# A change to a kernel

A Trainium2 kernel in raw Bass. Each change is traced through the code before it is run; then its result is given, and at the end why.

## The inputs

From the reference program:

~~~python
kernel_name = 'mk_perceiver_d1_seqx_r4_2d76fa'
~~~

The reference program's inputs, by name, type and shape:

~~~text
x: float32 [64, 32, 256]
ctx_1024: float32 [64, 257, 256]
L0_xattn_w_q: float32 [256, 1024]
L0_xattn_w_k: float32 [256, 1024]
L0_xattn_w_v: float32 [256, 1024]
L0_xattn_w_o: float32 [1024, 256]
L0_attn_Wq: float32 [256, 256]
L0_attn_Wk: float32 [256, 256]
L0_attn_Wv: float32 [256, 256]
L0_attn_Wo: float32 [256, 256]
L0_attn_bo: float32 [256]
L0_ffn_w_gate: float32 [704, 256]
L0_ffn_w_up: float32 [704, 256]
L0_ffn_w_down: float32 [256, 704]
~~~

## The kernel

This version passes the check below. Parts that the changes do not touch are left out, as marked.

~~~python
from contextlib import ExitStack
import concourse.bass as bass
from concourse import mybir
P = 128
ALU = mybir.AluOpType
ACT = mybir.ActivationFunctionType
F32 = mybir.dt.float32
U32 = mybir.dt.uint32
AX_X = mybir.AxisListType.X
LN_EPS = 1e-5
MASK_ADD = -10000.0
NEG_HUGE = -3.0e38
# ... lines 13 to 19 left out
        self.eng, self.sem, self.per_tile = eng, sem, per_tile
# ... lines 21 to 34 left out
def perceiver_layer(nc, x, ctx_1024, xw_q, xw_k, xw_v, xw_o, sw_q, sw_k, sw_v, sw_o, sb_o,
                    w_gate, w_up, w_down, out):
    B, SQ, D = x.shape
    SK = ctx_1024.shape[1]
    XI = xw_q.shape[1]
    F = w_gate.shape[0]
    H = 16
    XD, SD = XI // H, D // H
    N = B * SQ
    T = N // P
    BT = P // SQ
    KD = D // P
    XP = XI // P
    FC = -(-F // P)
    FR = F - (FC - 1) * P
    NB, FB = D // QBLK, F // QBLK
# ... lines 51 to 54 left out
    with ExitStack() as ctx:
        def sb(name, shape, dt=F32):
            return ctx.enter_context(nc.sbuf_tensor(name, shape, dt))
        def sem(name):
            return ctx.enter_context(nc.semaphore(name))
        bank = [ctx.enter_context(nc.psum_tensor(f"bank{i}", [P, 512], F32)) for i in range(4)]
# ... lines 61 to 64 left out
        y_scratch = nc.dram_tensor("y_scratch", (N, D), F32, kind="Internal").ap()
# ... lines 66 to 69 left out
        xwo = sb("xwo", [P, XP, D])
        swq, swk, swv, swo = (sb(n, [P, KD, D]) for n in ("swq", "swk", "swv", "swo"))
        bo_rows = sb("bo_rows", [P, D])
        wgT = sb("wgT", [P, KD, F])
        wuT = sb("wuT", [P, KD, F])
        wdT = sb("wdT", [P, FC, D])
# ... lines 76 to 79 left out
        xall = sb("xall", [P, T, D])
# ... lines 81 to 86 left out
        w_gate_at, w_up_at, w_down_at = 0, FC * D, 2 * FC * D
        SLAB = BT * SK * D // P
        with ExitStack() as st1:
            def psb(name, shape, dt=F32):
                return st1.enter_context(nc.sbuf_tensor("x_" + name, shape, dt))
            crows = psb("first_keys", [P, T, D])
            stats, mv = psb("ln_stats", [P, T, 6]), psb("ln_mv", [P, T, 2])
            ve, rstd = psb("ln_ve", [P, T]), psb("ln_rstd", [P, T])
            xn, c_now = psb("xn", [P, D]), psb("c_now", [P, D])
            xcT = psb("xcT", [P, 2 * KD, P])
            qT = psb("qT", [P, XP, P])
            kb = psb("k_blocks", [P, XP, BT, 2, SQ])
# ... lines 99 to 102 left out
            oT = psb("oT", [P, XP, P])
            slab = psb("ctx_slab", [P, SLAB])
            wk_abs = psb("wk_abs", [P, KD, XI])
            ones = psb("ones", [P, 2])
            pair_rows = psb("pair_rows", [P, 2])
            q_red, q_top = psb("q_red", [P, XP]), psb("q_top", [P, XP])
# ... lines 109 to 111 left out
            reach = psb("reach", [P, XP])
# ... lines 113 to 118 left out
            s_zeroed, s_blank = sem("pads_zeroed"), sem("k_blocks_zeroed")
            s_w = sem("ffn_weights_loaded")
            s_x = [sem(f"x_part{i}_loaded") for i in range(len(PARTS))]
            s_c = [sem(f"keys_part{i}_loaded") for i in range(len(PARTS))]
            s_qw, s_kw, s_vw, s_ow = sem("wq_loaded"), sem("wk_loaded"), sem("wv_loaded"), sem("wo_loaded")
            s_load = sem("later_weights_loaded")
            s_ln, s_ve, s_rstd = sem("ln_steps"), sem("ln_var_ready"), sem("ln_rstd_ready")
            s_xn = sem("xn_ready")
            s_t, s_tc = sem("xc_turned"), sem("xcT_ready")
            s_q, s_qc = sem("q_projected"), sem("qT_ready")
            s_cn = sem("c_now_ready")
            s_k, s_kc, s_kca = sem("k_projected"), sem("k_blocks_dve_ready"), sem("k_blocks_act_ready")
            s_v, s_vc = sem("v_projected"), sem("v_ready")
            s_s, s_sh, s_e, s_p = sem("scores"), sem("shifted"), sem("exp_ready"), sem("probsT_ready")
            s_o, s_oc = sem("out_ready"), sem("oT_ready")
            s_y, s_x1 = sem("y_projected"), sem("x1_ready")
            s_sl, s_slu, s_qu = sem("slab_loaded"), sem("slab_watched"), sem("queries_watched")
# ... lines 136 to 141 stand in the diff
            ctx_heads = ctx_1024.rearrange("(t f) s d -> f s t d", f=BT)
            ctx_slabs = ctx_1024.rearrange("b s d -> (b s d)").rearrange("(t p n) -> p t n", t=T, p=P)
            with nc.Block() as block:
                @block.sync
                def _(sp):
                    def load_rows(part):
                        t0, t1 = PARTS[part]
                        sp.dma_start(xall[:, t0:t1, :], x_dram[:, t0:t1, :]).then_inc(s_x[part], 16)
                        for f in range(BT):
                            sp.dma_start(crows[f * SQ:(f + 1) * SQ, t0:t1, :],
                                         ctx_heads[f, 0:SQ, t0:t1, :]).then_inc(s_c[part], 16)
                    def load_weight(dst, w, done):
                        sp.dma_start(dst[:], w.rearrange("(c p) n -> p c n", p=P)).then_inc(done, 16)
                    def load_slab(t):
                        sp.dma_start(slab[:], ctx_slabs[:, bass.ds(t, 1), :].rearrange("p o n -> p (o n)"))\
                            .then_inc(s_sl, 16)
                    load_rows(0)
# ... lines 159 to 166 left out
                    for at, w in ((w_gate_at, w_gate), (w_up_at, w_up)):
                        dst = w_raw[:, at:at + FC * D].rearrange("p (c d) -> p c d", c=FC)
# ... lines 169 to 181 left out
                def _(pool):
                    def masks():
                        nc.gpsimd.memset(ones[:], 1.0)
# ... lines 185 to 194 left out
                    def blanks():
# ... lines 196 to 198 left out
                        nc.gpsimd.memset(w_raw[FR:P, w_gate_at + (FC - 1) * D:w_gate_at + FC * D], 0.0)
                        nc.gpsimd.memset(w_raw[FR:P, w_up_at + (FC - 1) * D:w_up_at + FC * D], 0.0)\
# ... lines 201 to 232 left out
                def _(pe):
                    def turn(t):
                        pe.wait_ge(s_xn, t + 1)
                        pe.wait_ge(s_cn, t + 1)
                        for k in range(KD):
                            nc.tensor.transpose(bank[1][:, k * P:(k + 1) * P], xn[:, k * P:(k + 1) * P], ident[:])
                        for k in range(KD):
                            last = nc.tensor.transpose(bank[1][:, (KD + k) * P:(KD + k + 1) * P],
                                                       c_now[:, k * P:(k + 1) * P], ident[:])
                        last.then_inc(s_t, 1)
                    def project_q(t):
                        if not (isinstance(t, int) and t == 0):
                            pe.wait_ge(s_x1, t)
                        for j in range(XP):
# ... lines 247 to 251 left out
                    def project_k(t):
                        pe.wait_ge(s_tc, t + 1)
                        for j in range(XP):
                            for k in range(KD):
                                last = nc.tensor.matmul(bank[2 + j // 4][:, (j % 4) * P:(j % 4 + 1) * P],
# ... lines 257 to 259 left out
                    def scores(t):
# ... lines 261 to 263 left out
                        for j in range(XP):
                            for b in range(BT):
                                last = nc.tensor.matmul(bank[0][b * SQ:(b + 1) * SQ, j * 2 * SQ:(j + 1) * 2 * SQ],
# ... lines 267 to 279 left out
                    def weigh(t):
                        pe.wait_ge(s_p, t + 1)
                        pe.wait_ge(s_vc, t + 1)
                        for h in range(H):
                            j, half = h // 2, (h % 2) * XD
                            last = nc.tensor.matmul(bank45[half:half + XD, j // 4, (j % 4) * P:(j % 4 + 1) * P],
                                                    v[:, h * XD:(h + 1) * XD], pT[:, h, :],
                                                    start=True, stop=True, tile_position=(0, half))
                        last.then_inc(s_o, 1)
                    def output(t):
                        pe.wait_ge(s_oc, t + 1)
                        for j in range(XP):
                            last = nc.tensor.matmul(bank67[:, 0, 0:D], oT[:, j, :], xwo[:, j, :],
                                                    start=(j == 0), stop=(j == XP - 1))
                        last.then_inc(s_y, 1)
                    pe.wait_ge(s_const_ready, 1)
                    turn(0)
                    pe.wait_ge(s_kw, 16)
# ... lines 298 to 306 stand in the diff
                        project_k(t + 1)
                        project_q(t + 1)
                        weigh(t)
                        scores(t + 1)
                        project_v(t + 1, t + 1)
                        turn(t + 2)
                        output(t)
                    project_k(T - 1)
                    project_q(T - 1)
                    weigh(T - 2)
                    scores(T - 1)
# ... lines 318 to 334 stand in the diff
                        return src.rearrange("p (k n) -> p k n", n=P)
                    def copy_xc(t):
                        act.wait_ge(s_t, t + 1)
                        nc.scalar.copy(xcT[:], turned(bank[1][:])).then_inc(s_tc, 1)
                    def copy_q(t):
                        act.wait_ge(s_q, t + 1)
                        act.wait_ge(s_qu, t + 1)
                        nc.scalar.copy(qT[:].rearrange("p (a j) n -> p a (j n)", a=2), bank67[:]).then_inc(s_qc, 1)
                    def exp(t):
                        act.wait_ge(s_sh, t + 1)
                        nc.scalar.activation(pr[:], pr[:], ACT.Exp).then_inc(s_e, 1)
                    def copy_v(t):
                        act.wait_ge(s_v, t + 1)
                        nc.scalar.copy(v[:].rearrange("p (a n) -> p a n", a=2), bank45[:]).then_inc(s_vc, 1)
                    def copy_o(t):
                        act.wait_ge(s_o, t + 1)
                        nc.scalar.copy(oT[:].rearrange("p (a j) n -> p a (j n)", a=2), bank45[:]).then_inc(s_oc, 1)
                    def copy_keys(t):
                        nc.scalar.copy(c_now[:], crows[:, bass.ds(t, 1), :].rearrange("p o d -> p (o d)"))\
                            .then_inc(s_cn, 1)
                    def spread_k(t):
                        act.wait_ge(s_k, t + 1)
                        for i in range(2):
                            rows = slice(i * XD, (i + 1) * XD)
                            last = nc.scalar.copy(kb[rows, 4:8, :, i, :].rearrange("p j b k -> p (j b) k"),
                                                  bank[3][rows, :].rearrange("p (n k) -> p n k", k=SQ))
                        last.then_inc(s_kca, 1)
# ... lines 362 to 366 left out
                    spread_k(0)
# ... lines 368 to 372 left out
                    for t in (0, 1):
                        copy_keys(t + 2)
                        spread_k(t + 1)
# ... lines 376 to 381 left out
                    with act.Fori(2, T - 2) as t:
                        copy_keys(t + 2)
                        spread_k(t + 1)
# ... lines 385 to 389 left out
                    spread_k(T - 1)
# ... lines 391 to 396 left out
                def _(dve):
                    def tile_of(buf, t):
                        return buf[:, bass.ds(t, 1), :].rearrange("p o d -> p (o d)")
                    def normalise(t):
                        nc.vector.tensor_scalar(xn[:], tile_of(xall, t), mv[:, bass.ds(t, 1), 0:1].rearrange(
                            "p o e -> p (o e)"), rstd[:, bass.ds(t, 1)], ALU.subtract, ALU.mult).then_inc(s_xn, 1)
                    def spread_k(t):
                        dve.wait_ge(s_k, t + 1)
                        for i in range(2):
                            rows = slice(i * XD, (i + 1) * XD)
                            last = nc.vector.tensor_copy(kb[rows, 0:4, :, i, :].rearrange("p j b k -> p (j b) k"),
                                                         bank[2][rows, :].rearrange("p (n k) -> p n k", k=SQ))
                        last.then_inc(s_kc, 1)
                    def softmax_shift(t):
                        dve.wait_ge(s_s, t + 1)
                        step(nc.vector.scalar_tensor_tensor(
                            out=pr[:], in0=bank[0][:].rearrange("p (h k) -> p h k", h=H), scalar=XD ** -0.5,
                            in1=key_mask[:, 0:SQ].unsqueeze(1).to_broadcast([P, H, SQ]),
                            op0=ALU.mult, op1=ALU.add))
# ... lines 416 to 418 left out
                    def watch_queries(t):
# ... lines 420 to 423 left out
                        step(nc.vector.tensor_tensor(q_top[:], q_top[:], q_red[:], ALU.max))
# ... lines 425 to 432 left out
                    def softmax_divide(t):
                        dve.wait_ge(s_e, t + 1)
                        step(nc.vector.tensor_reduce(psum_[:], pr[:], AX_X, ALU.add))
                        step(nc.vector.reciprocal(pinv[:], psum_[:]))
                        step(nc.vector.tensor_tensor(pr[:], pr[:], pinv[:].unsqueeze(2).to_broadcast([P, H, SQ]),
                                                     ALU.mult))
# ... lines 439 to 443 left out
                    def weight_slice(n):
                        w_step.begin(n)
                        cols = w_raw[:, bass.ds(n * WS, WS)]
                        w_step(nc.vector.tensor_scalar(w_cur[:], cols, 1.0, None, ALU.mult))
# ... lines 448 to 453 left out
                    def add_residual(t):
                        dve.wait_ge(s_y, t + 1)
                        nc.vector.tensor_tensor(tile_of(xall, t), bank67[:, 0, 0:D], tile_of(xall, t),
                                                ALU.add).then_inc(s_x1, 1)
                    def row_statistics(part):
                        t0, t1 = PARTS[part]
                        dve.wait_ge(s_x[part], 16)
                        for t in range(t0, t1):
                            last = nc.vector.bn_stats(stats[:, t, :], xall[:, t, :])
                        start(last)
                        for t in range(t0, t1):
                            last = nc.vector.bn_aggr(mv[:, t, :], stats[:, t, :])
                        start(last)
                        start(nc.vector.tensor_scalar(ve[:, t0:t1], mv[:, t0:t1, 1], LN_EPS, None, ALU.add))
                        dve.sem_inc(s_ve, 1)
                    def tile_step(t, residual, context, rows, spread, slice_):
# ... lines 470 to 481 left out
                        if spread:
                            spread_k(t + 1)
                        if slice_:
                            weight_slice(t - W0)
                        step.end()
                    start = Chain(dve, s_ln, 3 * len(PARTS))
                    step = Chain(dve, s_d, 2 + 1 + 3 + BT)
                    slab_step = Chain(dve, s_dc, 1)
                    w_step = Chain(dve, s_dw, 9)
                    dve.sem_inc(s_x1, 1)
                    dve.sem_inc(s_qu, 1)
                    nc.vector.memset(kb[:], 0.0).then_inc(s_blank, 1)
                    nc.vector.memset(q_top[:], 0.0)
                    start.begin(0)
                    row_statistics(0)
                    dve.wait_ge(s_rstd, 1)
                    normalise(0)
# ... lines 499 to 509 stand in the diff
                    tile_step(1, True, True, True, True, False)
                    row_statistics(2)
                    dve.wait_ge(s_rstd, 3)
                    start.end()
                    dve.wait_ge(s_w, 16 * 5)
                    with dve.Fori(W0, T - 2) as t:
                        tile_step(t, True, True, True, True, True)
                    tile_step(T - 2, True, True, False, True, True)
                    watch_context(T - 2)
                    step.begin(T - 1)
                    softmax_shift(T - 1)
                    softmax_divide(T - 1)
                    turn_probs()
                    add_residual(T - 2)
                    watch_queries(T - 1)
# ... lines 525 to 532 stand in the diff
                    add_residual(T - 1)
                    dve.wait_ge(s_hb, 1)
                    fin(nc.vector.tensor_reduce(tops[0:XP, 1:2], bank[0][0:XP, 0:2], AX_X, ALU.max))
                    dve.sem_inc(s_tops, 1)
                    dve.wait_ge(s_topsall, 1)
                    fin(nc.vector.tensor_scalar(twice[:], tops_all[:, 0:1], tops_all[:, 1:2], 2.0 * XD ** -0.5,
                                                 ALU.mult, ALU.mult))
                    fin(nc.vector.tensor_scalar(needs_all_keys[:], twice[:], SCORE_ROOM, 0.0, ALU.is_le,
                                                 ALU.is_equal))
                    fin.end()
        with ExitStack() as st1:
            def psb(name, shape, dt=F32):
                return st1.enter_context(nc.sbuf_tensor("g_" + name, shape, dt))
            xnT = psb("xnT_all", [P, KD, N])
            stats = psb("ln_stats", [P, T, 6])
            mv = psb("ln_mv", [P, T, 2])
            ve = psb("ln_ve", [P, T])
            rstd = psb("ln_rstd", [P, T])
            xn = psb("ln_xn", [P, 2, D])
# ... lines 552 to 559 left out
            s_x1 = sem("g_x1_ready")
            rows_c = psb("ctx_rows", [P, KC, D])
            ctxT = psb("ctxT", [P, KD, SK])
            qz = psb("q_padded", [P, H, SQ])
            kT = psb("kT", [P, XP, SK])
# ... lines 565 to 570 left out
            oT = psb("oT", [P, XP, SQ])
            y = psb("y", [SQ, D])
# ... lines 573 to 593 left out
            NKV = XP + 2 * KC
# ... lines 595 to 599 left out
            with nc.Block() as block:
# ... lines 601 to 624 left out
                def _(pe):
                    with failed(pe):
                        for t in range(T):
# ... lines 628 to 630 left out
                            for k in range(KD):
                                last = nc.tensor.transpose(bank[t % 2][:, k * P:(k + 1) * P],
# ... lines 633 to 636 left out
                        with pe.Fori(0, B) as b:
# ... lines 638 to 645 left out
                            for j in range(XP):
                                for k in range(KD):
                                    last = nc.tensor.matmul(bank[0][:, j * SQ:(j + 1) * SQ],
# ... lines 649 to 653 left out
                            for n in range(NKV):
                                if n >= 2:
                                    pe.wait_ge(s_kvc, b * NKV + n)
                                for k in range(KD):
                                    if n < XP:
                                        last = nc.tensor.matmul(bank45[:, n % 2, 0:SK], xwk[:, k, n * P:(n + 1) * P],
                                                                ctxT[:, k, :], start=(k == 0), stop=(k == KD - 1))
                                    else:
                                        c, half = divmod(n - XP, 2)
# ... lines 663 to 670 left out
                            def scores(g):
                                for r in range(HG):
                                    h = g * HG + r
                                    last = nc.tensor.matmul(bank[1 + g % 2][r * SQ:(r + 1) * SQ, 0:SK], qz[:, h, :],
# ... lines 675 to 678 left out
                            for g in range(G):
# ... lines 680 to 682 left out
                                for c in range(KC):
                                    m = crows(c)
                                    last = nc.tensor.transpose(bank[3][0:m, c * P:(c + 1) * P],
# ... lines 686 to 700 left out
                            for j in range(XP):
                                last = nc.tensor.matmul(bank67[0:SQ, 1, 0:D], oT[:, j, :], xwo[:, j, :],
                                                        start=(j == 0), stop=(j == XP - 1))
                            last.then_inc(s_y, 1)
                @block.scalar
                def _(act):
                    with failed(act):
                        for t in range(T):
                            act.wait_ge(s_xt, t + 1)
                            nc.scalar.copy(xnT[:, :, t * P:(t + 1) * P],
                                           bank[t % 2][:, 0:KD * P].rearrange("p (k n) -> p k n", k=KD))\
# ... lines 712 to 714 left out
                        with act.Fori(0, B) as b:
                            act.wait_ge(s_ct, b + 2)
                            nc.scalar.copy(ctxT[:], keys[:, :, 0:SK]).then_inc(s_cc, 1)
                            for n in range(NKV):
                                act.wait_ge(s_kv, b * NKV + n + 1)
                                if n < XP:
                                    nc.scalar.copy(kT[:, n, :], bank45[:, n % 2, 0:SK]).then_inc(s_kvc, 1)
                                else:
                                    c, half = divmod(n - XP, 2)
# ... lines 724 to 726 left out
                            for g in range(G):
# ... lines 728 to 732 left out
                                for c in range(KC):
                                    m = crows(c)
                                    last = nc.scalar.copy(pT[0:m, g % 2, c, :], bank[3][0:m, c * P:(c + 1) * P])
                                last.then_inc(s_pc, 1)
                            act.wait_ge(s_o, b + 1)
                            nc.scalar.copy(oT[:], bank67[:, 0, 0:XP * SQ].rearrange("p (j q) -> p j q", j=XP))\
# ... lines 739 to 741 left out
                            nc.scalar.copy(y[:], bank67[0:SQ, 1, 0:D]).then_inc(s_yc, 1)
                @block.vector
                def _(dve):
                    with failed(dve):
# ... lines 746 to 754 left out
                        nc.vector.tensor_scalar(ve[:], mv[:, :, 1], LN_EPS, None, ALU.add).then_inc(s_ve, 1)
                        dve.wait_ge(s_rstd, 1)
                        for t in range(T):
                            if t >= 2:
                                dve.wait_ge(s_xt, t - 1)
                            nc.vector.tensor_scalar(xn[:, t % 2, :], xall[:, t, :], mv[:, t, 0:1], rstd[:, t:t + 1],
                                                    ALU.subtract, ALU.mult).then_inc(s_xn, 1)
# ... lines 762 to 765 left out
                        with dve.Fori(0, B) as b:
                            step.begin(b)
                            dve.wait_ge(s_q, b + 1)
                            for half in range(2):
                                rows = slice(half * XD, (half + 1) * XD)
                                nc.vector.tensor_copy(
                                    qz[rows, :, :].rearrange("p (j o) q -> p o j q", o=2)[:, half],
                                    bank[0][rows, 0:XP * SQ].rearrange("p (j q) -> p j q", j=XP)).then_inc(s_qc, 1)
                            for g in range(G):
                                dve.wait_ge(s_s, b * G + g + 1)
                                step(nc.vector.scalar_tensor_tensor(out=sc[:, g % 2, :], in0=bank[1 + g % 2][:, 0:SK],
                                                                    scalar=XD ** -0.5, in1=key_mask[:],
                                                                    op0=ALU.mult, op1=ALU.add))
# ... lines 779 to 782 left out
                                step(nc.vector.tensor_scalar(sc[:, g % 2, :], sc[:, g % 2, :], einv[:, g:g + 1], None,
                                                             ALU.mult))
# ... lines 785 to 787 left out
                        nc.vector.tensor_tensor(xall[:].rearrange("p t d -> p (t d)"),
                                                xall[:].rearrange("p t d -> p (t d)"),
                                                xnT[:].rearrange("p k n -> p (k n)"), ALU.add).then_inc(s_x1, 1)
                        dve.wait_ge(s_x1, 1)
        with ExitStack() as st2:
            def psb(name, shape, dt=F32):
                return st2.enter_context(nc.sbuf_tensor(name, shape, dt))
            n_stats, n_mv, n_ve, n_rstd = psb("n_stats", [P, T, 6]), psb("n_mv", [P, T, 2]), psb("n_ve", [P, T]), \
                psb("n_rstd", [P, T])
            n_xn = psb("n_xn", [P, D])
# ... lines 798 to 805 left out
            a_o = psb("a_o", [P, D])
            a_oT = psb("a_oT", [P, KD, P])
            a_res = psb("a_res", [P, D])
            f_stats, f_mv, f_ve, f_rstd = psb("f_stats", [P, 6]), psb("f_mv", [P, 4]), psb("f_ve", [P, 1]), \
                psb("f_rstd", [P, 1])
            f_xn = psb("f_xn", [P, D])
            f_pow_x = psb("f_pow_x", [P, D])
# ... lines 813 to 815 left out
            f_xq = psb("f_xq", [P, D])
# ... lines 817 to 820 left out
            f_hq = psb("f_hq", [P, F])
            f_hqT = psb("f_hqT", [P, FC, P])
            f_out = psb("f_out", [P, D])
            s_clear = sem("pads_cleared")
# ... lines 825 to 838 left out
            s_f_hq, s_f_ht, s_f_hc = sem("f_hq_ready"), sem("f_hq_turned"), sem("f_hqT_ready")
            s_f_d, s_f_out, s_stored = sem("f_down"), sem("f_out_ready"), sem("out_stored")
# ... lines 841 to 852 left out
            for at, dst in ((w_gate_at, wgT), (w_up_at, wuT)):
                for k in range(KD):
                    for c0, c1 in ((0, 4), (4, FC)):
                        n = min(c1 * P, F) - c0 * P
                        groups.append(([(at + c * D + k * P, P, min(P, F - c * P), (c - c0) * P)
                                        for c in range(c0, c1)], P, n, dst[:, k, c0 * P:c0 * P + n]))
            for c0 in range(0, FC, 2):
                for rows, cs in ((P, [c for c in (c0, c0 + 1) if F - c * P >= P]),
                                 (FR, [c for c in (c0, c0 + 1) if F - c * P < P])):
                    if cs:
                        groups.append(([(w_down_at + k * F + c * P, rows, P, (i * KD + k) * P)
                                        for i, c in enumerate(cs) for k in range(KD)], rows, len(cs) * D,
                                       wdT[0:rows, cs[0]:cs[-1] + 1, :].rearrange("p c d -> p (c d)")))
            per_step = -(-len(groups) // 3)
            def h_bank(t, half):
                return bank[half][:, :] if isinstance(t, int) and t == T - 2 else bank45[:, half, :]
            with nc.Block() as block:
                @block.sync
                def _(sp):
                    sp.sem_inc(s_stored, 16)
                    with sp.Fori(0, T) as t:
                        sp.wait_ge(s_f_out, t + 2)
                        sp.dma_start(out_dram[:, bass.ds(t, 1), :].rearrange("p o d -> p (o d)"),
                                     f_out[:]).then_inc(s_stored, 16)
                    sp.wait_ge(s_stored, 16 * T + 16)
                @block.gpsimd
                def _(pool):
# ... lines 880 to 887 left out
                    def residual(t):
                        pool.wait_ge(s_x2, t + 1)
                        nc.gpsimd.tensor_tensor(a_res[:], xall[:, bass.ds(t, 1), :].rearrange("p o d -> p (o d)"),
                                                bo_rows[:], ALU.add).then_inc(s_a_res, 1)
                    def step(t, project, attend, norm, gate, down):
                        if norm:
                            root(f_ve, f_rstd, s_f_ve, s_f_rstd, t - 1)
                        if attend:
                            pool.wait_ge(s_clear, 2)
                            residual(t)
                    roots(0)
                    nc.gpsimd.memset(a_v[:], 1.0).then_inc(s_clear, 1)
                    nc.gpsimd.memset(f_hqT[:], 0.0).then_inc(s_clear, 1)
# ... lines 901 to 903 left out
                def _(pe):
# ... lines 905 to 912 left out
                    def scores(t, added):
                        if added is not None:
                            pe.wait_ge(s_f_out, added)
                        pe.wait_ge(s_a_kb, t + 1)
                        pe.wait_ge(s_a_qc, t + 1)
                        for j in range(KD):
                            for b in range(BT):
                                last = nc.tensor.matmul(bank[2][b * SQ:(b + 1) * SQ, j * HT * SQ:(j + 1) * HT * SQ],
# ... lines 921 to 924 left out
                    def turn_h(t):
# ... lines 926 to 930 left out
                        last.then_inc(s_f_ht, 1)
                    def turn_xn(t):
                        pe.wait_ge(s_n_xn, t + 1)
                        for k in range(KD):
                            last = nc.tensor.transpose(bank[0][:, k * P:(k + 1) * P], n_xn[:, k * P:(k + 1) * P],
                                                       ident[:])
                        last.then_inc(s_n_xt, 1)
                    def down_product(t, shifted):
# ... lines 939 to 941 left out
                        else:
                            pe.wait_ge(s_f_out, t + 1)
                        for c in range(FC):
                            last = nc.tensor.matmul(bank[2][:, 0:D], f_hqT[:, c, :], wdT[:, c, :],
                                                    start=(c == 0), stop=(c == FC - 1))
                        last.then_inc(s_f_d, 1)
# ... lines 948 to 967 left out
                    def values(t):
# ... lines 969 to 972 left out
                        for h in range(H):
                            for b in range(BT):
                                rows = slice(b * SQ, (b + 1) * SQ)
                                last = nc.tensor.matmul(bank[1][rows, h * (SD + 1):(h + 1) * (SD + 1)],
# ... lines 977 to 979 left out
                    def project_qk(t):
                        pe.wait_ge(s_n_xc, t + 1)
                        for c, (w, j) in enumerate(((swq, 0), (swq, 1), (swk, 0), (swk, 1))):
                            for k in range(KD):
                                last = nc.tensor.matmul(bank[3][:, c * P:(c + 1) * P], w[:, k, j * P:(j + 1) * P],
                                                        n_xnT[:, k, :], start=(k == 0), stop=(k == KD - 1))
                        last.then_inc(s_a_qk, 1)
                    def project_v(t, hidden):
                        if hidden is not None:
                            pe.wait_ge(s_f_h, hidden)
                        for k in range(KD):
                            last = nc.tensor.matmul(bank67[:, 1, D:2 * D], n_xnT[:, k, :], swv[:, k, :],
                                                    start=(k == 0), stop=(k == KD - 1))
                        last.then_inc(s_a_v, 1)
                    def turn_o(t):
                        pe.wait_ge(s_a_oc, t + 1)
                        for k in range(KD):
                            last = nc.tensor.transpose(bank[0][:, k * P:(k + 1) * P], a_o[:, k * P:(k + 1) * P],
                                                       ident[:])
                        last.then_inc(s_a_ot, 1)
                    def output(t):
                        pe.wait_ge(s_a_otc, t + 1)
                        for k in range(KD):
                            last = nc.tensor.matmul(bank[1][:, 0:D], a_oT[:, k, :], swo[:, k, :],
                                                    start=(k == 0), stop=(k == KD - 1))
                        last.then_inc(s_a_y, 1)
                    def step(t, project, attend, norm, gate, down):
                        if gate:
                            turn_xq(t - 2, attend)
# ... lines 1009 to 1017 stand in the diff
                        if project:
                            turn_xn(t + 1)
                        if gate:
                            gate_up(t - 2, t - 2 if down and not last_gate else None)
                        if last_gate:
                            turn_h(t - 3)
                        if down:
                            down_product(t - 3, t + 1 if attend else None)
                        if project:
                            project_qk(t + 1)
                        if attend:
                            values(t)
                        if project:
                            project_v(t + 1, t - 1 if gate else None)
                        if attend:
                            turn_o(t)
                    steps(pe, step)
                @block.scalar
                def _(act):
# ... lines 1037 to 1042 left out
                    def copy_h(t):
                        act.wait_ge(s_f_ht, t + 1)
# ... lines 1045 to 1048 left out
                    def copy_xn(t):
                        act.wait_ge(s_n_xt, t + 1)
                        nc.scalar.copy(n_xnT[:], turned(bank[0][:, :], KD)).then_inc(s_n_xc, 1)
# ... lines 1052 to 1057 left out
                    def tanh(t):
                        act.wait_ge(s_f_g, t + 1)
                        nc.scalar.activation(f_th[:], bank45[:].rearrange("p a n -> p (a n)")[:, 0:F], ACT.Tanh,
                                             scale=0.5).then_inc(s_f_th, 1)
                    def copy_qk(t):
                        act.wait_ge(s_a_qk, t + 1)
                        nc.scalar.copy(a_qT[:], turned(bank[3][:, :], KD)).then_inc(s_a_qc, 1)
                        for h in range(HT):
                            last = nc.scalar.activation(
                                a_kb[:, :, :, h, :], bank[3][:, KD * P:].rearrange("p (j b k) -> p j b k", j=KD, b=BT),
                                ACT.Copy, scale=head_rows[:, h:h + 1])
                        last.then_inc(s_a_kb, 1)
                    def copy_v(t):
                        act.wait_ge(s_a_v, t + 1)
                        nc.scalar.copy(a_v[:, :, 0:SD], bank67[:, 1, D:2 * D].rearrange("p (h d) -> p h d", h=H))\
                            .then_inc(s_a_vc, 1)
                    def copy_oT(t):
                        act.wait_ge(s_a_ot, t + 1)
                        nc.scalar.copy(a_oT[:], turned(bank[0][:, :], KD)).then_inc(s_a_otc, 1)
# ... lines 1077 to 1082 stand in the diff
                            copy_weights((t + 1) * per_step)
                        if project:
# ... lines 1085 to 1099 stand in the diff
                    dve.sem_inc(s_x2, 1)
                    dve.sem_inc(s_f_out, 1)
                    a_step = Chain(dve, s_a, A_STEPS)
                    x_step = Chain(dve, s_fx, X_STEPS)
                    f_step = Chain(dve, s_f, F_STEPS)
                    def tile_of(t):
                        return xall[:, bass.ds(t, 1), :].rearrange("p o d -> p (o d)")
                    def blocks(a):
                        return a.rearrange("p (n e) -> p n e", e=QBLK)
                    def normalise_n(t):
# ... lines 1110 to 1115 stand in the diff
                            dve.wait_ge(s_a_s, t + 1)
                            a_step.later(nc.vector.scalar_tensor_tensor(
                                out=a_s[:], in0=bank[2][:].rearrange("p (h k) -> p h k", h=H), scalar=D ** -0.5,
                                in1=causal[:].unsqueeze(1).to_broadcast([P, H, SQ]), op0=ALU.mult, op1=ALU.add))
                        if project and attend:
                            dve.wait_ge(s_n_xt, t + 1)
                            normalise_n(t + 1)
                        if attend:
                            a_step.sync()
                            a_step.later(nc.vector.tensor_reduce(a_m[:], a_s[:], AX_X, ALU.max))
                        if norm:
                            x_step.begin(t - 1)
                            dve.wait_ge(s_a_y, t)
                            dve.wait_ge(s_a_res, t)
                            x_step.later(nc.vector.tensor_tensor(tile_of(t - 1), bank[1][:, 0:D], a_res[:], ALU.add))
                        if attend:
                            a_step.sync()
                            nc.vector.tensor_tensor(a_s[:], a_s[:], a_m[:].unsqueeze(2).to_broadcast([P, H, SQ]),
                                                    ALU.subtract).then_inc(s_a_sh, 1)
                        if norm:
                            x_step.sync()
                            dve.sem_inc(s_x2, 1)
                            x_step(nc.vector.bn_stats(f_stats[:], tile_of(t - 1)))
                            variance(nc, x_step, f_stats, f_mv)
                            nc.vector.tensor_scalar(f_ve[:], f_mv[:, 3:4], LN_EPS, None, ALU.add).then_inc(s_f_ve, 1)
                        if attend:
                            dve.wait_ge(s_a_e, t + 1)
                            nc.vector.transpose(a_sT[:], a_s[:]).then_inc(s_a_st, 1)
                        if norm:
                            dve.wait_ge(s_f_rstd, t)
                            x_step(nc.vector.tensor_scalar(f_xn[:], tile_of(t - 1), f_mv[:, 0:1], f_rstd[:],
                                                           ALU.subtract, ALU.mult))
                            xv = blocks(f_xn[:])
                            scale_blocks(nc, x_step, xv, xv, f_amax_x[:], f_scale_x[:], f_inv_x[:], NB)
                        if gate:
                            f_step.begin(t - 2)
                            dve.wait_ge(s_f_th, t - 1)
                            f_step.later(nc.vector.scalar_tensor_tensor(
                                out=f_h[:], in0=f_th[:], scalar=1.0,
                                in1=bank45[:].rearrange("p a n -> p (a n)")[:, 0:F], op0=ALU.add, op1=ALU.mult))
                        if norm:
# ... lines 1157 to 1159 left out
                        if gate:
                            f_step.sync()
                            dve.wait_ge(s_f_u, t - 1)
                            f_step.later(nc.vector.scalar_tensor_tensor(
                                out=f_h[:], in0=f_h[:], scalar=0.5,
                                in1=bank67[:].rearrange("p a n -> p (a n)")[:, 0:F], op0=ALU.mult, op1=ALU.mult))
                        if norm:
                            subtract_magic(nc, x_step, f_xn[:], f_pow_x[:])
                        if gate:
                            f_step.sync()
                            dve.sem_inc(s_f_h, 1)
                            f_step.later(nc.vector.tensor_reduce(f_amax[:], blocks(f_h[:]), AX_X, ALU.max,
                                                                 apply_absolute_value=True))
                        if norm and gate:
                            dve.wait_ge(s_f_xt, t - 1)
                        if norm:
                            rescale(nc, x_step, xv, f_scale_x[:], NB, blocks(f_xq[:]), s_f_xq)
                            x_step.end()
                        if gate:
                            f_step.sync()
                            f_step(nc.vector.tensor_scalar(f_scale[:], f_amax[:], 1.0 / 6.0, 1e-12, ALU.mult, ALU.max))
                            f_step(nc.vector.reciprocal(f_inv[:], f_scale[:]))
# ... lines 1182 to 1192 stand in the diff
                            dve.wait_ge(s_a_o, t + 1)
                            heads = bank[1][:, 0:H * (SD + 1)].rearrange("p (h d) -> p h d", h=H)
                            a_step(nc.vector.reciprocal(a_inv[:].unsqueeze(2), heads[:, :, SD:SD + 1]))
                            nc.vector.tensor_tensor(a_o[:].rearrange("p (h d) -> p h d", h=H), heads[:, :, 0:SD],
                                                    a_inv[:].unsqueeze(2).to_broadcast([P, H, SD]),
                                                    ALU.mult).then_inc(s_a_oc, 1)
                            a_step.end()
                        if gate:
# ... lines 1201 to 1208 stand in the diff
                        for t in range(t0, t1):
                            last = nc.vector.bn_stats(n_stats[:, t, :], xall[:, t, :])
                        n_step(last)
                        for t in range(t0, t1):
                            last = nc.vector.bn_aggr(n_mv[:, t, :], n_stats[:, t, :])
                        n_step(last)
                        n_step(nc.vector.tensor_scalar(n_ve[:, t0:t1], n_mv[:, t0:t1, 1], LN_EPS, None, ALU.add))
                        dve.sem_inc(s_n_ve, 1)
                        if t0 == 0:
                            dve.wait_ge(s_n_rstd, 1)
                            normalise_n(0)
                    n_step.end()
                    dve.wait_ge(s_n_rstd, 2)
                    steps(dve, step)
def variance(nc, step, stats, mv):
    n = 256
    nc.vector.tensor_scalar(mv[:, 0:1], stats[:, 1:2], stats[:, 4:5], 0.5, ALU.add, ALU.mult)
    nc.vector.tensor_scalar(mv[:, 1:2], stats[:, 1:2], stats[:, 4:5], 0.5, ALU.subtract, ALU.mult)
    step(nc.vector.tensor_scalar(mv[:, 2:3], stats[:, 2:3], stats[:, 5:6], 1.0 / n, ALU.add, ALU.mult))
    step(nc.vector.scalar_tensor_tensor(out=mv[:, 3:4], in0=mv[:, 1:2], scalar=mv[:, 1:2], in1=mv[:, 2:3],
                                        op0=ALU.mult, op1=ALU.add))
def scale_blocks(nc, step, w, xn, amax, scale, inv, nb):
    step(nc.vector.tensor_reduce(amax, w, AX_X, ALU.max, apply_absolute_value=True))
    step(nc.vector.tensor_scalar(scale, amax, 1.0 / 6.0, 1e-12, ALU.mult, ALU.max))
    step(nc.vector.reciprocal(inv, scale))
    step(nc.vector.tensor_tensor(xn, w, inv.unsqueeze(2).to_broadcast([P, nb, QBLK]), ALU.mult))
# ... lines 1235 to 1237 left out
def take_magic(nc, step, p2):
    step.sync()
    step.later(nc.vector.tensor_scalar(p2, p2, 1.0, ROUND_MAGIC, ALU.max, ALU.mult))
def add_magic(nc, step, xn, p2):
    step.sync()
    step.later(nc.vector.scalar_tensor_tensor(out=xn, in0=xn, scalar=BELOW_ONE, in1=p2, op0=ALU.mult, op1=ALU.add))
# ... lines 1244 to 1246 left out
def rescale(nc, step, xn, scale, nb, out, done):
    step.sync()
    nc.vector.tensor_tensor(out, xn, scale.unsqueeze(2).to_broadcast([P, nb, QBLK]), ALU.mult).then_inc(done, 1)
# ... lines 1250 to 1276 left out
~~~

## The check

Each version is built for the chip and then run in the instruction-level simulator with its race detector on. The run must end, and the outputs must be finite and agree with the reference within bounds. A version can fail by a data race, a semaphore race, a deadlock, NaN or inf, wrong values, a read of memory that it has not written, or a refusal by the build. The simulator fills memory that was never written with NaN and refuses most reads of bytes that still belong to an earlier tile.

## Change 1, to the kernel above

~~~diff
--- before.py
+++ after.py
@@ -136,6 +136,7 @@
             s_d, s_dc, s_dw = sem("softmax_steps"), sem("slab_steps"), sem("weight_steps")
             s_wq = sem("weight_slice_quantised")
             s_wabs, s_col = sem("wk_abs_ready"), sem("wk_columns_summed")
+            s_colc = sem("column_sums_copied")
             s_reach, s_hb = sem("reach_ready"), sem("head_bound_ready")
             s_fin = sem("bound_steps")
             s_tops, s_topsall = sem("tops_ready"), sem("tops_all_ready")
@@ -298,9 +299,15 @@
                     project_k(0)
                     pe.wait_ge(s_qw, 16)
                     project_q(0)
+                    pe.wait_ge(s_wabs, 2)
+                    for j in range(XP):
+                        last = nc.tensor.matmul(bank[1][:, j:j + 1], wk_abs[:, 0, j * P:(j + 1) * P], ones[:, 0:1],
+                                                start=True, stop=True)
+                    last.then_inc(s_col, 1)
                     scores(0)
                     pe.wait_ge(s_vw, 16)
                     project_v(0, None)
+                    pe.wait_ge(s_colc, 1)
                     turn(1)
                     pe.wait_ge(s_ow, 16)
                     with pe.Fori(0, T - 2) as t:
@@ -318,17 +325,11 @@
                     project_v(T - 1, T - 1)
                     output(T - 2)
                     weigh(T - 1)
-                    pe.wait_ge(s_wabs, 1)
-                    for j in range(XP):
-                        for k in range(KD):
-                            last = nc.tensor.matmul(bank[1][:, j:j + 1], wk_abs[:, k, j * P:(j + 1) * P],
-                                                    ones[:, 0:1], start=(k == 0), stop=(k == KD - 1))
-                    last.then_inc(s_col, 1)
-                    pe.wait_ge(s_x1, T)
-                    output(T - 1)
                     pe.wait_ge(s_reach, 1)
                     nc.tensor.matmul(bank[0][0:XP, 0:2], reach[:], pair_rows[:], start=True, stop=True)\
                         .then_inc(s_hb, 1)
+                    pe.wait_ge(s_x1, T)
+                    output(T - 1)
                 @block.scalar
                 def _(act):
                     def turned(src):
@@ -499,11 +500,16 @@
                     nc.vector.memset(pT[:], 0.0)
                     dve.wait_ge(s_t, 1)
                     normalise(1)
-                    spread_k(0)
-                    row_statistics(1)
                     dve.wait_ge(s_kw, 16)
                     nc.vector.tensor_scalar(wk_abs[:].bitcast(U32), xwk[:].bitcast(U32), 0x7FFFFFFF, None,
                                             ALU.bitwise_and).then_inc(s_wabs, 1)
+                    dve.wait_ge(s_wabs, 1)
+                    nc.vector.tensor_tensor(wk_abs[:, 0, :], wk_abs[:, 0, :], wk_abs[:, 1, :], ALU.add)\
+                        .then_inc(s_wabs, 1)
+                    spread_k(0)
+                    row_statistics(1)
+                    dve.wait_ge(s_col, 1)
+                    nc.vector.tensor_copy(reach[:], bank[1][:, 0:XP]).then_inc(s_colc, 1)
                     dve.wait_ge(s_rstd, 2)
                     dve.wait_ge(s_const_ready, 2)
                     tile_step(0, False, False, True, True, False)
@@ -525,8 +531,7 @@
                     step.end()
                     fin = Chain(dve, s_fin, 4)
                     fin.begin(0)
-                    dve.wait_ge(s_col, 1)
-                    fin(nc.vector.tensor_tensor(reach[:], bank[1][:, 0:XP], q_top[:], ALU.mult))
+                    fin(nc.vector.tensor_tensor(reach[:], reach[:], q_top[:], ALU.mult))
                     dve.sem_inc(s_reach, 1)
                     weight_slice(T - 1 - W0)
                     watch_context(T - 1)
@@ -1009,9 +1014,11 @@
                         if attend:
                             scores(t, t - 2 if down else None)
                         last_gate = gate and not norm
+                        if norm and not attend:
+                            output(t - 1)
                         if down and not last_gate:
                             turn_h(t - 3)
-                        if norm:
+                        if norm and attend:
                             output(t - 1)
                         if project and not gate:
                             turn_weights((t + 1) * per_step)
@@ -1077,6 +1084,8 @@
                     def step(t, project, attend, norm, gate, down):
                         if gate:
                             copy_xq(t - 2)
+                        if gate and not norm:
+                            tanh(t - 2)
                         if down:
                             copy_h(t - 3)
                         if project and not gate:
@@ -1085,15 +1094,16 @@
                             copy_xn(t + 1)
                         if attend:
                             exp(t)
-                        if gate:
+                        if gate and norm:
                             tanh(t - 2)
                         if project:
                             copy_qk(t + 1)
+                        if project and not attend:
+                            act.wait_ge(s_clear, 2)
                         if project:
                             copy_v(t + 1)
                         if attend:
                             copy_oT(t)
-                    act.wait_ge(s_clear, 2)
                     steps(act, step)
                 @block.vector
                 def _(dve):
@@ -1110,6 +1120,10 @@
                         nc.vector.tensor_scalar(n_xn[:], tile_of(t),
                                                 n_mv[:, bass.ds(t, 1), 0:1].rearrange("p o e -> p (o e)"),
                                                 n_rstd[:, bass.ds(t, 1)], ALU.subtract, ALU.mult).then_inc(s_n_xn, 1)
+                    def add_out(t):
+                        dve.wait_ge(s_f_d, t + 1)
+                        dve.wait_ge(s_stored, 16 * t + 16)
+                        nc.vector.tensor_tensor(f_out[:], bank[2][:, 0:D], tile_of(t), ALU.add).then_inc(s_f_out, 1)
                     def step(t, project, attend, norm, gate, down):
                         if attend:
                             a_step.begin(t)
@@ -1182,11 +1196,8 @@
                             f_step.later(nc.vector.tensor_tensor(blocks(f_hn[:]), blocks(f_h[:]),
                                                                  f_inv[:].unsqueeze(2).to_broadcast([P, FB, QBLK]),
                                                                  ALU.mult))
-                        if down:
-                            dve.wait_ge(s_f_d, t - 2)
-                            dve.wait_ge(s_stored, 16 * (t - 3) + 16)
-                            nc.vector.tensor_tensor(f_out[:], bank[2][:, 0:D], tile_of(t - 3), ALU.add)\
-                                .then_inc(s_f_out, 1)
+                        if down and (norm or not gate):
+                            add_out(t - 3)
                         if gate:
                             take_exponents(nc, f_step, f_hn[:], f_pow[:])
                         if attend:
@@ -1201,8 +1212,12 @@
                             take_magic(nc, f_step, f_pow[:])
                             add_magic(nc, f_step, f_hn[:], f_pow[:])
                             subtract_magic(nc, f_step, f_hn[:], f_pow[:])
+                            if down and not norm:
+                                dve.wait_ge(s_f_ht, t - 2)
                             rescale(nc, f_step, blocks(f_hn[:]), f_scale[:], FB, blocks(f_hq[:]), s_f_hq)
                             f_step.end()
+                        if down and gate and not norm:
+                            add_out(t - 3)
                     n_step = Chain(dve, s_n, 3 * len(N_PARTS))
                     n_step.begin(0)
                     for t0, t1 in N_PARTS:
~~~

### Trace

1. The diff, in order.
- New semaphore `s_colc`.
- PE head: column sums into `bank[1][:, 0:XP]` after `project_q(0)`, on `s_wabs` 2. `turn(1)` waits `s_colc` 1.
- PE tail: column sums removed. The `reach` matmul into `bank[0]` now precedes the `s_x1` T wait and `output(T - 1)`.
- DVE head: `wk_abs` moves ahead of `spread_k(0)`, its two K chunks are added in place, and `reach` is copied from bank 1.
- DVE `fin`: `reach` is multiplied in place, without the `s_col` wait.
- PE stage 2: at t=T, `output(t - 1)` precedes `turn_h(t - 3)`.
- ACT stage 2: at the last gate, `tanh` precedes `copy_h`. The `s_clear` wait moves into the first step.
- DVE stage 2: `add_out`. At t=T+1 it follows the rescale, which gains a wait on `s_f_ht`.

2. Shapes. `variance` has n=256, so D=256 and KD=2. `bank[2 + j // 4]` over XP fits XP=8, with XI=1024 and XD=64. `wk_abs` is [128, 2, 1024]. Adding chunks 0 and 1 and then contracting 128 rows against `ones` gives the same column sum as two accumulating matmuls, up to fp32 rounding. Each column j is a single `start=True` matmul, so no open partial sum is lost when the next start clears bits. Both operands of the new add are fp32 in SBUF and start at partition 0.

3. Who still holds bank 1 when the sums are written? `turn(0)` fills all 512 columns and ACT `copy_xc(0)` reads them before `s_tc` 1. `project_k(0)` has `pe.wait_ge(s_tc, t + 1)` and comes earlier on PE, so that read is over. DVE reads the columns after `s_col` 1, and PE waits `s_colc` 1 before `turn(1)`. ACT's next read of bank 1 needs `s_t` 2. No overlap, bank collisions included.

4. Are `wk_abs` and `ones` ready? The bitwise op follows `s_kw` 16 and raises `s_wabs` to 1. DVE waits 1, and the add raises it to 2, which PE needs. The Trainium skill's Vector engine page warns that the flush between two ops does not make a same-engine read-after-write safe; the wait covers that. `ones` is the first memset of `masks()`, and PE begins with `s_const_ready` 1. The increments of that semaphore are in left-out lines. The printed position of the memset favours it being covered, but this remains open.

5. Can the head deadlock? DVE reaches `wk_abs` after `s_t` 1, from `turn(0)`. `spread_k(0)` needs `s_k` 1, given by `project_k(0)` before PE's new wait. `row_statistics(1)` needs a DMA and its own chain. The `s_col` wait needs PE through `project_q(0)` and `s_wabs` 2, both already supplied. PE's `scores(0)` needs K blocks that DVE wrote before its wait. `turn(1)` needs `s_xn` 2, from `normalise(1)`, which came earlier. The graph has no cycle.

6. `reach` is written by a copy that increments `s_colc`, which DVE never waits on. Is the later in-place multiply ordered after it? PE waits `s_colc` 1, then runs `turn(1)` and later `scores(1)`; DVE's `softmax_shift(1)` waits `s_s` 2. That path reaches DVE long before `fin`, so the read is ordered. `fin` still has four links: multiply, reduce, `twice`, `needs_all_keys`.

7. PE tail. Could `s_reach` depend on `output(T - 1)`, now behind it? DVE reaches it after `add_residual(T - 2)`, which needs the earlier `output(T - 2)`, and `watch_queries(T - 1)`. No dependence on the last output. Bank 0 last held `scores(T - 1)`, read by `softmax_shift(T - 1)` before `s_reach`. `s_x1` starts at 1 and gains T-1 residuals, reaching T. `add_residual(T - 1)` then gets its `s_y`.

8. Stage 2, t=T: PE runs `turn_xq(T-2)`, `output(T-1)`, `turn_h(T-3)`. `output` waits `s_a_otc` T, from ACT `copy_oT(T-1)` in step T-1. Its bank 1 held the heads of T-1; DVE read them before `s_a_oc`, on which `turn_o(T-1)` waited. `turn_h(T-3)` goes to bank45. A middle step such as t=5 has `attend` true and keeps its old order.

9. ACT at t=T+1: `tanh(T-1)` waits `s_f_g` T, and PE issues `gate_up(T-1)` before `turn_h(T-2)`, so `copy_h(T-2)` afterwards does not block it. Does `tanh` overwrite `f_th` still wanted for T-2? The gate product depends on the normalised row T-1, signalled by `s_f_xq` in DVE step T. On DVE that signal follows `f_step.sync()` after the op that read `f_th`, and also follows the sync for the op reading bank67. The read has completed. `h_bank` sends h(T-2) to banks 0 and 1, apart from bank45 that `tanh` reads.

10. `s_clear`: the only step with `project` and no `attend` is t=-1, before its `copy_v`. `a_v` is first written by ACT there, after the memset. `f_hqT` is first written by `copy_h` at t=3, later on the same queue. The pool raises `s_clear` after `roots(0)`, which needs only the DVE statistics.

11. DVE at t=T+1. The old `add_out(T-2)` waited for the down product, which implied `turn_h(T-2)` had read `f_hq`. Without it, would the rescale for T-1 overwrite `f_hq` early? The new line is `dve.wait_ge(s_f_ht, t - 2)`, that is T-1. Turns 0 to T-2 are T-1 turns, so the count is exact. PE's `turn_h(T-2)` needs `s_f_hq` T-1, raised in DVE step T, and its preceding `gate_up(T-1)` needs earlier results. No cycle appears.

12. `s_f_out` starts at 1. `down_product(T-2)` waits T-1, met by rows 0 to T-3. `down_product(T-1)` waits T, met by `add_out(T-2)` after the rescale, which needs only `s_f_d` T-1 and `s_stored`. At T+2, `gate` is false and `add_out(T-1)` runs by the first condition. Each row is added once, and bank 2 is not overwritten before its read.

13. Weighing: every printed reordering has its count or path. The riskiest new access is the `f_hq` rewrite at T+1, closed by the `s_f_ht` wait; the early read of bank 1 is closed by `s_col` and `s_colc`. What remains is the early use of `ones`, whose signal is unseen. The forecast is a pass.

Verdict before the run: it passes the check (chance of passing: 82 in 100).

### Result

The version passed the check.

## Why change 1 passed

A near version failed with a data race:

~~~text
RaceCondition: Single-core race (core 0)
WRITE(f_hq) without proper synchronization with prior op READ(f_hq) which is PE instruction #3318, but this WRITE is only synchronized with PE instructions through #3317.
Prior Instruction I-2544 :  PE Matmult wait:S[f_hq_ready]>=15 out=[dt.float32@bank0_set:[[512, 128], [1, 128]]] in=[dt.float32@ident_set:[[128, 128], [1, 128]], dt.float32@f_hq_set:[[704, 128], [1, 128]]] start_tensor_calc=True stop_tensor_calc=True is_transpose=True tile_size=(128, 128) tile_position=(0, 0) 
[cut]
~~~

From that version to this one:

~~~diff
--- before.py
+++ after.py
@@ -1213,4 +1213,6 @@
                             add_magic(nc, f_step, f_hn[:], f_pow[:])
                             subtract_magic(nc, f_step, f_hn[:], f_pow[:])
+                            if down and not norm:
+                                dve.wait_ge(s_f_ht, t - 2)
                             rescale(nc, f_step, blocks(f_hn[:]), f_scale[:], FB, blocks(f_hq[:]), s_f_hq)
                             f_step.end()
~~~

The riskiest move is in the step at t = T+1, where `gate` and `down` hold and `norm` does not. DVE rescales row T-1 into the single buffer `f_hq` while PE's `turn_h(T-2)` may still be reading row T-2 from it. The old order ran the output add first. Its `dve.wait_ge(s_f_d, t - 2)` implied that PE had finished the down product and the turns before it. Change 1 moves `add_out(t - 3)` behind the rescale, so that cover is lost.

The near version shows this. Its message names a WRITE of `f_hq` against a PE transpose from `f_hq` into bank 0 that waits `f_hq_ready` >= 15. `turn_h(T-2)` waits T-1, so T = 16, and only row T-2 goes to bank 0 in `h_bank`. The write was synchronized with PE only through #3317, and the read is #3318.

The two versions differ only in `if down and not norm:` and `dve.wait_ge(s_f_ht, t - 2)`. At t = 17 that wait asks for 15, the count after turns 0 to 14, each ending in `last.then_inc(s_f_ht, 1)`. In every other step with both gate and down, `add_out` still precedes the rescale and its `s_f_d` wait protects the buffer. The deciding rule, that a reused buffer's write must be ordered after its last read, comes from the message and the code.

The trace in hindsight. The forecast was right. Step 11 decided it: it named the lost `s_f_d` cover, asked whether the rescale overwrites `f_hq` early, and counted the new wait as T-1, which is 15 with T = 16. The message's wait for 15 matches its "needs `s_f_hq` T-1". Step 4 left open whether `s_const_ready` 1 covers `ones`; the pass settles that for the simulator. Step 10 rested on the left-out bodies of `roots` and `steps`, and step 12 took `gate` false at T+2 from the unseen `steps`; the pass fits both. The chip was not run.

To carry over. When a consumer op is moved behind the next write of a single buffer, list what its waits also protected, and check that the write is still ordered after the buffer's last read, as here by a wait with the right count.
